# A change to a kernel

A Trainium2 kernel in raw Bass. Each change is traced through the code before it is run; then its result is given, and at the end why.

## The inputs

From the reference program:

~~~python
kernel_name = 'mk_adaln_d1_jaxref_r4_376f7b'
~~~

The reference program's inputs, by name, type and shape:

~~~text
L0_attn_x: float32 [1, 2048, 512]
L0_attn_Q_w: float32 [16, 512, 128]
L0_attn_Q_b: float32 [16, 128]
L0_attn_K_w: float32 [16, 512, 128]
L0_attn_K_b: float32 [16, 128]
L0_attn_V_w: float32 [16, 512, 128]
L0_attn_V_b: float32 [16, 128]
L0_attn_O_w: float32 [16, 128, 512]
L0_attn_O_b: float32 [512]
L0_ffn_Wr: float32 [512, 64]
L0_ffn_router_bias: float32 [64]
L0_ffn_Wg: float32 [64, 512, 128]
L0_ffn_Wu: float32 [64, 512, 128]
L0_ffn_Wd: float32 [64, 128, 512]
L0_ffn_Sg: float32 [2, 512, 512]
L0_ffn_Su: float32 [2, 512, 512]
L0_ffn_Sd: float32 [2, 512, 512]
L0_c: float32 [1, 512]
L0_wmod: float32 [512, 3072]
~~~

## The kernel

This version passes the check below. Parts that the changes do not touch are left out, as marked.

~~~python
from contextlib import ExitStack
import numpy as np
import concourse.bass as bass
from concourse import mybir
F32 = mybir.dt.float32
F32R = mybir.dt.float32r
BF16 = mybir.dt.bfloat16
F16 = mybir.dt.float16
I32 = mybir.dt.int32
U32 = mybir.dt.uint32
ALU = mybir.AluOpType
ACT = mybir.ActivationFunctionType
AX_X = mybir.AxisListType.X
P = 128
class SbufMap:
    def __init__(self, nc, at):
        self.nc, self.at = nc, at
    def place(self, name, shape, dtype):
        size = int(np.prod(shape[1:])) * (2 if dtype in (BF16, F16) else 4)
        t = self.nc.alloc_sbuf_tensor_at(name, list(shape), dtype, offset=self.at)
        self.at += (size + 31) // 32 * 32
        return t
def adaln_block(nc, x, Q_w, Q_b, K_w, K_b, V_w, V_b, O_w, O_b, Wr, router_bias, Wg, Wu, Wd, Sg, Su, Sd,
                c_in, wmod, out):
    _, S, D = x.shape
    H, _, DH = Q_w.shape
    E, _, HE = Wg.shape
    NS, _, HS = Sg.shape
    TOPK = 4
    CAP = 128
    NT = S // P
    DC = D // P
    QB = S // 512
    TB = 4
# ... lines 35 to 41 stand in the diff
    yb_dram = nc.dram_tensor("yb_dram", [E * CAP, D], F32, kind="Internal").ap()
    with ExitStack() as ctx:
        def sem(name):
            return ctx.enter_context(nc.semaphore(name))
# ... lines 46 to 52 stand in the diff
        base = (nc.sbuf_base + 63) // 64 * 64
        keep = SbufMap(nc, base)
        ident = keep.place("ident", [P, P], F32)
        causal = keep.place("causal", [P, TB * P], BF16)
        modT = keep.place("modT", [P, 6 * DC], F32)
        scale_a = keep.place("scale_a", [P, DC], F32)
        scale_b = keep.place("scale_b", [P, DC], F32)
        ga_bc = keep.place("ga_bc", [P, D], F32)
# ... lines 61 to 72 stand in the diff
        rinv = keep.place("rinv", [P, TB], F32)
        c_col = keep.place("c_col", [P, DC], F32)
        c_exp = keep.place("c_exp", [P, DC], F32)
        c_sig = keep.place("c_sig", [P, DC], F32)
# ... lines 77 to 105 stand in the diff
        p_hi16 = a.place("p_hi16", [P, QB, TB, 512], F16)
# ... lines 107 to 113 left out
        h_tmp = pre.place("h_tmp", [P, DC, 512], F32)
# ... lines 115 to 122 left out
        HH = TB
# ... lines 124 to 131 stand in the diff
        a_early = SbufMap(nc, w_at).place("a_early", [P, EARLY, HH, P], F32)
# ... lines 133 to 143 left out
        h2T_lo = SbufMap(nc, exps_at).place("h2T_lo", [P, DC, S], F32R)
# ... lines 145 to 151 stand in the diff
        h2_tmp = f.place("h2_tmp", [P, 512], F32)
# ... lines 153 to 223 left out
        raw_landed = [sem(f"raw_landed_{n}") for n in "qkv"]
        consts = sem("consts")
        c_step = sem("c_step")
        c_act = sem("c_act")
        mod_mm, mod_out = sem("mod_mm"), sem("mod_out")
        dve_step = sem("dve_step")
        pool_step = sem("pool_step")
        pool_waited, sp_waited, dve_waited = sem("pool_waited"), sem("sp_waited"), sem("dve_waited")
# ... lines 232 to 241 stand in the diff
        rsum_scaled, rinv_ready = sem("rsum_scaled"), sem("rinv_ready")
# ... lines 243 to 245 left out
        at_ready, at_stored = sem("at_ready"), sem("at_stored")
# ... lines 247 to 269 left out
        xb_turned, xbT_ready = sem("xb_turned"), sem("xbT_ready")
# ... lines 271 to 277 stand in the diff
        NG = len(order)
# ... lines 279 to 281 left out
        def nth(kind, j, h):
            return h * NG + (G[kind, j] + 1)
# ... lines 284 to 287 left out
        def strips_before(j):
            return sum(units(i) for i in range(j))
# ... lines 290 to 301 left out
        NSTRIP = strips_before(QB)
# ... lines 303 to 311 left out
        TU = H // HH
# ... lines 313 to 331 left out
        SUMS = [strip[2], pv, gen[0], gen[1]]
# ... lines 333 to 344 left out
        def _(sp):
            def wait_alone(semaphore, value):
                sp.wait_ge(semaphore, value)
                sp.sem_inc(sp_waited, 1)
# ... lines 349 to 369 left out
            def load_weights(h):
                for n in range(3):
                    sp.wait_ge(w_split, h * 3 + (n + 1))
                    sp.dma_start(raw[n][:], w_dram[n][bass.ds(h + 1, 1)].rearrange("o p c d -> (o p) c d")
                                 ).then_inc(raw_landed[n], 16)
# ... lines 375 to 403 left out
            def store_at(h, j):
                wait_alone(at_ready, h * QB + (j + 2))
                sp.dma_start(at_dram[bass.ds(h, 1), :, 512 * j:512 * j + 512].rearrange("o p s -> (o p) s"), at_f[:]
                             ).then_inc(at_stored, 16)
            def stage(h, j, prev, nxt):
                if j == 0:
# ... lines 410 to 423 stand in the diff
                if hd < WOS:
                    sp.wait_ge(w_split, 3 * H)
                else:
                    sp.wait_ge(wo_split, hd - WOS + 1)
# ... lines 428 to 550 left out
        def _(pool):
            steps = [0]
            def link(ins):
                steps[0] += 1
                ins.then_inc(pool_step, 1)
                pool.wait_ge(pool_step, steps[0])
            def wait_alone(semaphore, value):
                pool.wait_ge(semaphore, value)
                pool.sem_inc(pool_waited, 1)
            link(nc.gpsimd.memset(ident[:], 0.0))
            nc.gpsimd.affine_select(out=ident[:], in_=ident[:], compare_op=ALU.not_equal, fill=1.0, base=0,
                                    pattern=[[-1, P]], channel_multiplier=1).then_inc(consts, 1)
            diagonal = causal[:, (TB - 1) * P:TB * P]
            link(nc.gpsimd.memset(causal[:], 0.0))
# ... lines 565 to 570 stand in the diff
                link(nc.gpsimd.tensor_scalar(veps[:, tiles], meanvar[:, tiles, 1], EPS, None, ALU.add))
                nc.gpsimd.tensor_tensor(rstd[:, tiles], veps[:, tiles], neghalf[:, tiles], ALU.pow
                                        ).then_inc(ln_rstd, 1)
            def ln_lo(b):
# ... lines 575 to 622 stand in the diff
                nc.gpsimd.tensor_tensor(wo_part(1, hd), wo_raw(hd), wo_part(0, hd).bitcast(F32), ALU.subtract
                                        ).then_inc(wo_split, 1)
            pool.wait_ge(ob_landed, 16)
            nc.gpsimd.tensor_tensor(gob[:], ga_bc[:], gob[:], ALU.mult).then_inc(gob_ready, 1)
# ... lines 627 to 652 left out
            with pool.Fori(0, E // EX) as g:
                for i in range(EX):
# ... lines 655 to 657 left out
                    nc.gpsimd.indirect_dma_start(
                        out=xb[:, i, :], out_offset=None, in_=n2_dram,
                        in_offset=bass.IndirectOffsetOnAxis(ap=tok_now[:, i:i + 1], axis=0)).then_inc(xb_landed[i], 16)
            for i in range(EX):
                pool.wait_ge(yb_stored[i], 16 * (E // EX + 1))
# ... lines 663 to 675 stand in the diff
            nc.scalar.activation(c_exp[:], c_col[:], ACT.Exp, scale=-1.0).then_inc(c_act, 1)
            def ln_modulate(b):
                for ch in range(DC):
                    act.wait_ge(ln_turned, DC * b + ch + 1)
# ... lines 680 to 709 stand in the diff
                    for g in range(min(j, prev[1]) + 1):
                        act.wait_ge(p_turned[slot_of(prev[1], g)], slot_turned(prev[1], g, prev[0]))
                act.wait_ge(rinv_ready, h * NT + (TB * j + t + 1))
                row = exps[:, t, 0:512 * (j + 1)].rearrange("p (g c) -> p g c", c=512)
                nc.scalar.activation(p_hi16[:, 0:j + 1, t, :], row, ACT.Copy, scale=rinv[:, t:t + 1]).then_inc(p_hi, 1)
            def attended(h, j):
                act.wait_ge(pv_group, summed(j, j, h))
                act.wait_ge(at_stored, h * (16 * QB) + 16 * (j + 1))
                act.wait_ge(at_scaled, h * 2 + 2)
# ... lines 719 to 737 stand in the diff
                    exp_row(h, j, 2)
                    exp_row(h, j, 3)
                    gen_hi_of("q", nxt[1], nxt[0])
                    gen_hi_of("k", nxt[1], nxt[0])
                    for t in range(TB):
                        probs_hi(h, j, prev, t)
                else:
                    probs_hi(h, j, prev, 0)
                    probs_hi(h, j, prev, 1)
                    exp_row(h, j, 2)
                    exp_row(h, j, 3)
                    probs_hi(h, j, prev, 2)
                    probs_hi(h, j, prev, 3)
                if prev is not None:
                    attended(*prev)
                if j == 0:
# ... lines 754 to 764 stand in the diff
# ... lines 765 to 772 left out
            with act.Fori(0, H - 1) as h:
# ... lines 774 to 780 stand in the diff
# ... lines 781 to 785 left out
            h, j, prev = H - 1, QB - 1, (H - 1, QB - 2)
# ... lines 787 to 895 left out
        def _(dve):
            steps = [0]
            def link(ins):
                steps[0] += 1
                ins.then_inc(dve_step, 1)
                dve.wait_ge(dve_step, steps[0])
# ... lines 902 to 928 left out
            def scale_of(first, dst):
                link(nc.vector.tensor_scalar(dst[:], modT[:, first:first + DC], 1.0, None, ALU.add))
                dve.sem_inc(mod_out, 1)
# ... lines 932 to 937 left out
            def gen_out_of(kind, j, h):
# ... lines 939 to 963 stand in the diff
                for ch in range(j + 1):
                    u = strips_before(j) + t * (j + 1) + ch
# ... lines 966 to 982 stand in the diff
                nc.vector.tensor_scalar(rsum_small[:, t:t + 1], rsum[:, t:t + 1], 1.0 / PSCALE, None, ALU.mult
                                        ).then_inc(rsum_scaled, 1)
                dve.wait_ge(rsum_scaled, n)
                nc.vector.reciprocal(rinv[:, t:t + 1], rsum_small[:, t:t + 1]).then_inc(rinv_ready, 1)
            def probs_lo(h, j, t):
                dve.wait_ge(p_hi, h * NT + (TB * j + t + 1))
# ... lines 989 to 998 stand in the diff
                if j == 1:
                    gen_out_of("v", 1, h)
                if j == 0:
                    row_inverse(h, j, 2)
                    row_inverse(h, j, 3)
                    gen_out_of("q", nxt[1], nxt[0])
                    gen_out_of("k", nxt[1], nxt[0])
                    probs_lo(h, j, 0)
                    probs_lo(h, j, 1)
                else:
                    probs_lo(h, j, 0)
# ... lines 1010 to 1015 stand in the diff
                    hn, jn = nxt
# ... lines 1017 to 1035 stand in the diff
            dve.wait_ge(mod_mm, 2)
# ... lines 1037 to 1049 stand in the diff
            gen_out_of("q", 0, 0)
# ... lines 1051 to 1056 left out
            dve.sem_inc(mod_out, 1)
            dve.wait_ge(mod_mm, 6)
# ... lines 1059 to 1071 stand in the diff
            with dve.Fori(0, H - 1) as h:
# ... lines 1073 to 1079 stand in the diff
                nc.vector.tensor_tensor(h2T_lo[:, ch, cols], h2_tmp[:], h2T_hi[:, ch, cols].bitcast(F32),
                                        ALU.subtract).then_inc(ln_split, 1)
# ... lines 1082 to 1107 left out
            def out_tile(i):
# ... lines 1109 to 1116 left out
                nc.vector.tensor_tensor(acc[:, i, :], o_tmp[:], acc[:, i, :], ALU.add).then_inc(o_summed, 1)
            h, j = H - 1, QB - 1
# ... lines 1119 to 1124 stand in the diff
            probs_lo(h, j, 0)
# ... lines 1126 to 1217 left out
                dve.wait_ge(dve_step, steps[0])
# ... lines 1219 to 1225 stand in the diff
                    nc.vector.max_index(idx[:, t, :], vals[:, t, :], scores[:, t, :]).then_inc(dve_step, 1)
# ... lines 1227 to 1308 left out
            def combine_beside(step):
                if step not in COMBINE:
                    return
# ... lines 1312 to 1318 stand in the diff
                    dve.sem_inc(gath_free, 1)
# ... lines 1320 to 1324 left out
        def _(pe):
# ... lines 1326 to 1344 left out
            def project(kind, j, h):
# ... lines 1346 to 1350 left out
                if j == 0:
                    pe.wait_ge(w_split, h * 3 + (n + 1))
                for ch in range(DC):
                    cols = slice(512 * j, 512 * j + 512)
# ... lines 1355 to 1370 stand in the diff
                    last = matmul3(o[:, 0:w], qT_hi[:, rows], qT_lo[:, rows], kT_hi[:, cols], kT_lo[:, cols],
                                   True, True)
                    last.then_inc(strip_done, 1)
            def sum_values(h, j):
                pe.wait_ge(at_ready, h * QB + (j + 1))
                pe.wait_ge(v_turned, h * (16 * QB) + 16 * (j + 1))
                for g in range(j + 1):
                    slot = slot_of(j, g)
                    pe.wait_ge(p_turned[slot], slot_turned(j, g, h))
                    for kt in range(TB):
                        t0 = kt if g == j else 0
                        out = pv[:, P * t0:512].rearrange("p (t q) -> p t q", q=P)
                        last = matmul3(out, v16[:, g, 0, kt, :], v16[:, g, 1, kt, :], pT[:, slot, 0, t0:TB, kt, :],
                                       pT[:, slot, 1, t0:TB, kt, :], g == 0 and kt == 0, g == j and kt == TB - 1)
                    last.then_inc(pv_group, 1)
            def ln2_turn(b, ch):
# ... lines 1387 to 1389 left out
                if b == QB - 1 and ch >= 2:
                    pe.wait_ge(ln_mod, n - 1)
                for t in range(TB):
# ... lines 1393 to 1418 stand in the diff
            pe.wait_ge(mod_landed[0], 16)
# ... lines 1420 to 1428 stand in the diff
            pe.wait_ge(mod_landed[2], 16)
            pe.wait_ge(mod_out, 1)
            mod_rows(pv, 0)
            pe.wait_ge(mod_out, 3)
# ... lines 1433 to 1440 stand in the diff
            stage(0, 0, None, (0, 1))
            with pe.Fori(0, H - 1) as h:
# ... lines 1443 to 1449 stand in the diff
                    sum_values(H - 1, QB - 1)
                if i >= GENS:
                    pe.wait_ge(o_out, i - GENS + 1)
# ... lines 1453 to 1643 left out
~~~

## The check

Each version is built for the chip and then run in the instruction-level simulator with its race detector on. The run must end, and the outputs must be finite and agree with the reference within bounds. A version can fail by a data race, a semaphore race, a deadlock, NaN or inf, wrong values, a read of memory that it has not written, or a refusal by the build. The simulator fills memory that was never written with NaN and refuses most reads of bytes that still belong to an earlier tile.

## Change 1, to the kernel above

~~~diff
--- before.py
+++ after.py
@@ -35,7 +35,10 @@
     SC = NS * HS // P
     EPS = 1e-5
     SCALE = float(DH) ** -0.5
-    MASKED = -1e5 / SCALE
+    MASKED = -1e36
+    H_TOP, W_TOP = 2.0 ** 6, 2.0 ** 9
+    S_TOP = H_TOP * W_TOP
+    LOGIT = SCALE * W_TOP * W_TOP / (S_TOP * S_TOP)
     assert DH == P and HE == P and D == 512 and CAP == P and S <= 2048
     n2_dram = nc.dram_tensor("n2_dram", [S, D], F32, kind="Internal").ap()
     at_dram = nc.dram_tensor("at_dram", [H, P, S], F32, kind="Internal").ap()
@@ -46,7 +49,7 @@
         def bank(name):
             return ctx.enter_context(nc.psum_tensor(name, [P, 512], F32))
         STRIPS, GENS, PTS = 4, 3, 4
-        PSCALE, VMOST = 2.0 ** 14, 2.0 ** 14
+        PSCALE = 2.0 ** 14
         strip = [bank(f"strip{i}") for i in range(STRIPS)]
         gen = [bank(f"gen{i}") for i in range(GENS)]
         pv = bank("pv")
@@ -61,12 +64,16 @@
         gb_bc = keep.place("gb_bc", [P, D], F32)
         biasT = keep.place("biasT", [P, 3 * H], F32)
         bias_now = keep.place("bias_now", [P, 3], F32)
+        logit_next = keep.place("logit_next", [P, 2], F32)
+        logit_now = keep.place("logit_now", [P, 2], F32)
+        bias_s = keep.place("bias_s", [P, 2], F32)
         stats = keep.place("stats", [P, NT, 6], F32)
         meanvar = keep.place("meanvar", [P, NT, 2], F32)
         rstd = keep.place("rstd", [P, NT], F32)
         veps = keep.place("veps", [P, NT], F32)
         neghalf = keep.place("neghalf", [P, NT], F32)
         cmax = keep.place("cmax", [P, TB, QB], F32)
+        cmin = keep.place("cmin", [P, TB, QB], F32)
         nbias = keep.place("nbias", [P, TB], F32)
         rsum = keep.place("rsum", [P, TB], F32)
         rsum_small = keep.place("rsum_small", [P, TB], F32)
@@ -77,29 +84,48 @@
         sc_col = keep.place("sc_col", [P, DC], F32)
         h_most = keep.place("h_most", [P, DC], F32)
         shift_most = keep.place("shift_most", [P, DC], F32)
-        h_most_bf = keep.place("h_most_bf", [P, DC], BF16)
         v_most = keep.place("v_most", [P, 1], F32)
-        v_scale = keep.place("v_scale", [P, 1], F32)
         at_scale = keep.place("at_scale", [P, 1], F32)
         at_bias = keep.place("at_bias", [P, 1], F32)
         a = SbufMap(nc, keep.at)
         hT_at = a.at
-        hT_hi = a.place("hT_hi", [P, DC, S], F32R)
-        hT_lo = a.place("hT_lo", [P, DC, S], F32R)
-        w_at = a.at
-        w_hi_t = [a.place(f"w{n}_hi", [P, DC, P], F32R) for n in "qkv"]
-        w_lo_t = [a.place(f"w{n}_lo", [P, DC, P], F32R) for n in "qkv"]
+        hT_hi = a.place("hT_hi", [P, DC, S], F16)
+        hT_lo = a.place("hT_lo", [P, DC, S], F16)
+        w_abs = a.place("w_abs", [P, 3, DC, P], BF16)
+        w_pair = a.place("w_pair", [P, 3, 2, P], BF16)
+        w_one = a.place("w_one", [P, 3, P], BF16)
+        b_diag = a.place("b_diag", [P, 3, P], BF16)
+        w_sum = a.place("w_sum", [P, 3, P], BF16)
+        h_rows = a.place("h_rows", [P, DC, P], BF16)
+        bound = a.place("bound", [P, 3, P], F32)
+        fac = a.place("fac", [P, 3, P], F32)
+        fac_tmp = a.place("fac_tmp", [P, 3, P], F32)
+        sizesT = a.place("sizesT", [P, 3 * H], F32)
+        sizes_now = a.place("sizes_now", [P, 3], F32)
+        ones_w = a.place("ones_w", [P, P], BF16)
+        h_bound = a.place("h_bound", [P, DC], F32)
+        h_part = a.place("h_part", [P, DC], F32)
+        mod_scale = a.place("mod_scale", [P, DC], F32)
+        mod_shift = a.place("mod_shift", [P, DC], F32)
+        qk_sum = a.place("qk_sum", [P, 1], F32)
+        qk_inv = a.place("qk_inv", [P, 1], F32)
+        fac_col = a.place("fac_col", [P, 3], F32)
+        assert a.at <= hT_at + 2 * DC * S * 4
+        a.at = w_at = hT_at + 2 * DC * S * 4
+        w_hi_t = [a.place(f"w{n}_hi", [P, DC, P], F16) for n in "qkv"]
+        w_lo_t = [a.place(f"w{n}_lo", [P, DC, P], F16) for n in "qkv"]
+        a.at = w_at + 6 * DC * P * 4
         raw = [a.place(f"w{n}_raw", [P, DC, P], F32) for n in "qkv"]
         kqv_at = a.at
-        kT_hi = a.place("kT_hi", [P, S], F32R)
-        kT_lo = a.place("kT_lo", [P, S], F32R)
-        qT_hi = a.place("qT_hi", [P, 512], F32R)
-        qT_lo = a.place("qT_lo", [P, 512], F32R)
-        v16_at = a.at
+        kT_hi = a.place("kT_hi", [P, S], F16)
+        kT_lo = a.place("kT_lo", [P, S], F16)
+        qT_hi = a.place("qT_hi", [P, 512], F16)
+        qT_lo = a.place("qT_lo", [P, 512], F16)
+        a.at = v16_at = kqv_at + 2 * (S + 512) * 4
         v16 = a.place("v16", [P, QB, 2, TB, P], F16)
         vT16 = a.place("vT16", [P, 2, 512], F16)
         at_f = a.place("at_f", [P, 512], F32)
-        wv_abs = a.place("wv_abs", [P, DC, P], BF16)
+        a.at += DC * P * 2
         exps_at = a.at
         exps = a.place("exps", [P, TB, S], F32)
         halves_at = a.at
@@ -124,8 +150,10 @@
         AUS, AFS = 4, 2
         WOS = len(raw)
         assert H == QB * DC and D == 512
+        wo = SbufMap(nc, hT_at).place("wo", [P, H, 2, D], F32R)
+        assert hT_at + H * 2 * D * 4 <= w_at
         def wo_part(part, hd):
-            return (hT_hi, hT_lo)[part][:, hd % DC, D * (hd // DC):D * (hd // DC) + D]
+            return wo[:, (hd + H // 2) % H, part, :]
         def wo_raw(hd):
             return raw[hd % WOS][:].rearrange("p c d -> p (c d)")
         EARLY = 6
@@ -145,7 +173,7 @@
         assert exps_at + DC * S * 4 <= halves_at
         assert halves_at + DC * S * 4 <= pT_at
         EX = 4
-        GATHS, GATHERS_OUT = 4, 3
+        GATHS = 4
         f = SbufMap(nc, w_at)
         n2 = f.place("n2", [P, 1, TB, D], F32)
         o_tmp = f.place("o_tmp", [P, D], F32)
@@ -232,10 +260,11 @@
         tile_stat = sem("tile_stat")
         ln_stats, ln_rstd, ln_norm = sem("ln_stats"), sem("ln_rstd"), sem("ln_norm")
         ln_turned, ln_mod, ln_split = sem("ln_turned"), sem("ln_mod"), sem("ln_split")
-        exps_clear = sem("exps_clear")
-        w_hi, w_split, bias_ready = sem("w_hi"), sem("w_split"), sem("bias_ready")
-        abs_ready, v_bound, at_scaled = sem("abs_ready"), sem("v_bound"), sem("at_scaled")
-        v_scaled_half, v_scaled, abs_half = sem("v_scaled_half"), sem("v_scaled"), sem("abs_half")
+        w_step, w_split, bias_ready = sem("w_step"), sem("w_split"), sem("bias_ready")
+        h_bounded, w_featured, abs_ready = sem("h_bounded"), sem("w_featured"), sem("abs_ready")
+        sum_step, w_summed, w_bounds, bound_out = sem("sum_step"), sem("w_summed"), sem("w_bounds"), sem("bound_out")
+        fac_step, fac_ready = sem("fac_step"), sem("fac_ready")
+        cols_ready, at_scaled = sem("cols_ready"), sem("at_scaled")
         gen_done, gen_hi, gen_out = sem("gen_done"), sem("gen_hi"), sem("gen_out")
         strip_done, strip_out = sem("strip_done"), sem("strip_out")
         row_logits, row_probs = sem("row_logits"), sem("row_probs")
@@ -271,7 +300,7 @@
         e_gu, e_silu, e_h = sem("e_gu"), sem("e_silu"), sem("e_h")
         e_down, yb_ready = sem("e_down"), sem("yb_ready")
         yb_stored = [sem(f"yb_stored{i}") for i in range(EX)]
-        g_landed = [[sem(f"g_landed{i}_{k}") for k in range(TOPK)] for i in range(GATHS)]
+        g_landed = [[sem(f"g_landed{i}_{k}") for k in range(2)] for i in range(GATHS)]
         gath_free, combined = sem("gath_free"), sem("combined")
         out_stored = sem("out_stored")
         order = [(kind, j) for j in range(QB) for kind in "qkv"]
@@ -410,14 +439,13 @@
                     turn_values(h, 0, h)
                 turn_first_rows(h, j)
                 turn_last_rows(h, j)
-                if j == 1:
-                    load_weights(h)
                 if prev is not None:
                     store_at(*prev)
                 if nxt is not None and nxt[1] > 1:
                     turn_values(*nxt, nxt[0])
             stage(0, 0, None, (0, 1))
             with sp.Fori(0, H - 1) as h:
+                load_weights(h)
                 for hh, j, prev, nxt in stages(h, False):
                     stage(hh, j, prev, nxt)
             def load_wo(hd):
@@ -565,6 +593,7 @@
             nc.gpsimd.affine_select(out=diagonal, in_=diagonal, compare_op=ALU.is_ge, fill=MASKED, base=0,
                                     pattern=[[-1, P]], channel_multiplier=1).then_inc(consts, 1)
             nc.gpsimd.memset(neghalf[:], -0.5).then_inc(consts, 1)
+            nc.gpsimd.memset(ones_w[:], 1.0).then_inc(consts, 1)
             def ln_scales(base, b):
                 pool.wait_ge(ln_stats, base + TB * b + TB)
                 tiles = slice(TB * b, TB * b + TB)
@@ -575,48 +604,72 @@
                 for ch in range(DC):
                     pool.wait_ge(ln_mod, DC * b + ch + 1)
                     cols = slice(512 * b, 512 * b + 512)
-                    nc.gpsimd.tensor_tensor(hT_lo[:, ch, cols], h_tmp[:, ch, :], hT_hi[:, ch, cols].bitcast(F32),
+                    nc.gpsimd.tensor_tensor(hT_lo[:, ch, cols], h_tmp[:, ch, :], hT_hi[:, ch, cols],
                                             ALU.subtract).then_inc(ln_split, 1)
-            def split_lo(n, h):
-                pool.wait_ge(w_hi, h * 3 + (n + 1))
-                nc.gpsimd.tensor_tensor(w_lo_t[n][:], raw[n][:], w_hi_t[n][:].bitcast(F32), ALU.subtract
-                                        ).then_inc(w_split, 1)
-            def value_weight_sizes(h):
-                wait_alone(w_hi, h * 3 + 3)
-                wait_alone(v_bound, h + 1)
-                nc.gpsimd.tensor_scalar(wv_abs[:], raw[2][:], 0.0, 2.0, ALU.max, ALU.mult).then_inc(abs_half, 1)
-                pool.wait_ge(abs_half, h + 1)
-                nc.gpsimd.tensor_tensor(wv_abs[:], wv_abs[:], raw[2][:], ALU.subtract).then_inc(abs_ready, 1)
+            def by_feature(n):
+                return nc.gpsimd.tensor_tensor(raw[n][:], raw[n][:], h_bound[:].unsqueeze(2).to_broadcast([P, DC, P]),
+                                               ALU.mult)
             def take_bias(h):
-                src = biasT[:].rearrange("p (n h) -> p n h", n=3)[:, :, bass.ds(h, 1)].rearrange("p n o -> p (n o)")
-                nc.gpsimd.tensor_copy(bias_now[:], src).then_inc(bias_ready, 1)
-            pool.sem_inc(v_bound, 1)
-            pool.wait_ge(consts, 3)
+                for now, src in ((bias_now, biasT), (sizes_now, sizesT)):
+                    rows = src[:].rearrange("p (n h) -> p n h", n=3)[:, :, bass.ds(h, 1)].rearrange("p n o -> p (n o)")
+                    ins = nc.gpsimd.tensor_copy(now[:], rows)
+                ins.then_inc(bias_ready, 1)
+            def sizes_of_bias(out):
+                return nc.gpsimd.tensor_tensor(out[:], ident[:].unsqueeze(1).to_broadcast([P, 3, P]),
+                                               sizes_now[:].unsqueeze(2).to_broadcast([P, 3, P]), ALU.mult)
+            def split(n, h):
+                wait_alone(fac_ready, h + 1)
+                nc.gpsimd.tensor_tensor(raw[n][:], raw[n][:], fac[:, n:n + 1, :].to_broadcast([P, DC, P]), ALU.mult
+                                        ).then_inc(w_step, 1)
+                wait_alone(w_step, h * 6 + (2 * n + 1))
+                nc.gpsimd.tensor_copy(w_hi_t[n][:], raw[n][:]).then_inc(w_step, 1)
+                wait_alone(w_step, h * 6 + (2 * n + 2))
+                nc.gpsimd.tensor_tensor(w_lo_t[n][:], raw[n][:], w_hi_t[n][:], ALU.subtract).then_inc(w_split, 1)
+            def prepare(h):
+                for n in range(3):
+                    wait_alone(raw_landed[n], h * 16 + 16)
+                    by_feature(n).then_inc(w_featured, 1)
+                wait_alone(at_scaled, h * 2 + 2)
+                wait_alone(cols_ready, h)
+                take_bias(h)
+                wait_alone(bias_ready, h + 1)
+                wait_alone(w_summed, h)
+                sizes_of_bias(b_diag).then_inc(sum_step, 1)
+                wait_alone(abs_ready, h + 1)
+                nc.gpsimd.tensor_tensor(w_pair[:], w_abs[:, :, 0:2, :], w_abs[:, :, 2:4, :], ALU.add).then_inc(sum_step, 1)
+                wait_alone(sum_step, h * 3 - 1)
+                nc.gpsimd.tensor_tensor(w_one[:], w_pair[:, :, 0, :], w_pair[:, :, 1, :], ALU.add).then_inc(sum_step, 1)
+                wait_alone(sum_step, h * 3)
+                wait_alone(w_bounds, h)
+                nc.gpsimd.tensor_tensor(w_sum[:], w_one[:], b_diag[:], ALU.add).then_inc(w_summed, 1)
+                wait_alone(gen_done, nth("v", QB - 1, h - 1))
+                for n in range(3):
+                    split(n, h)
+            pool.wait_ge(consts, 4)
             ln_scales(0, 0)
             pool.wait_ge(mod_out, 1)
-            nc.gpsimd.tensor_copy(bias_now[:], biasT[:].rearrange("p (n h) -> p n h", n=3)[:, :, 0]
-                                  ).then_inc(bias_ready, 1)
+            take_bias(0)
+            pool.wait_ge(bias_ready, 1)
+            sizes_of_bias(w_sum).then_inc(w_summed, 1)
             ln_scales(0, 1)
-            split_lo(0, 0)
-            split_lo(1, 0)
-            value_weight_sizes(0)
-            split_lo(2, 0)
+            pool.wait_ge(h_bounded, 1)
+            pool.wait_ge(abs_ready, 1)
+            for n in range(3):
+                by_feature(n).then_inc(w_featured, 1)
+            pool.wait_ge(w_featured, 3)
+            split(0, 0)
             ln_lo(0)
+            split(1, 0)
             ln_scales(0, 2)
             ln_scales(0, 3)
             ln_lo(1)
+            split(2, 0)
             ln_lo(2)
             ln_lo(3)
-            pool.wait_ge(ln_split, NT)
-            nc.gpsimd.memset(exps[:], 0.0).then_inc(exps_clear, 1)
             with pool.Fori(0, H - 1) as h:
-                split_lo(0, h + 1)
-                split_lo(1, h + 1)
-                value_weight_sizes(h + 1)
-                split_lo(2, h + 1)
-                take_bias(h + 1)
+                prepare(h + 1)
             for hd in range(H):
-                pool.wait_ge(gen_done, nth("v", hd // DC, H - 1))
+                pool.wait_ge(gen_done, nth("v", 0 if hd < H // 2 else QB - 1, H - 1))
                 pool.wait_ge(wo_landed[hd % WOS], 16 * (hd // WOS + 1))
                 nc.gpsimd.tensor_copy(wo_part(0, hd), wo_raw(hd)).then_inc(wo_hi_ready, 1)
                 pool.wait_ge(wo_hi_ready, hd + 1)
@@ -663,13 +716,13 @@
             for t in range(NT):
                 pool.wait_ge(gath_free, t + 1)
                 for k in range(TOPK):
-                    n = t * TOPK + k - GATHERS_OUT
-                    if n >= 0:
-                        pool.wait_ge(g_landed[n // TOPK % GATHS][n % TOPK], 16 * (n // (TOPK * GATHS) + 1))
+                    n = 2 * t + k // 2 - 1
+                    if k % 2 == 0 and n >= 0:
+                        pool.wait_ge(g_landed[n // 2 % GATHS][n % 2], 32 * (n // (2 * GATHS) + 1))
                     nc.gpsimd.indirect_dma_start(
                         out=gath[t % GATHS][:, k, :], out_offset=None, in_=yb_dram,
                         in_offset=bass.IndirectOffsetOnAxis(ap=slot_u[:, t, k:k + 1], axis=0)
-                    ).then_inc(g_landed[t % GATHS][k], 16)
+                    ).then_inc(g_landed[t % GATHS][k // 2], 16)
         @block.scalar
         def _(act):
             act.wait_ge(c_landed, 16)
@@ -680,30 +733,33 @@
                     if b >= 1:
                         act.wait_ge(ln_split, DC * (b - 1) + ch + 1)
                     nc.scalar.activation(hT_hi[:, ch, 512 * b:512 * b + 512], strip[ch][:], ACT.Identity,
-                                         bias=modT[:, ch:ch + 1], scale=scale_a[:, ch:ch + 1])
+                                         bias=mod_shift[:, ch:ch + 1], scale=mod_scale[:, ch:ch + 1])
                     nc.scalar.activation(h_tmp[:, ch, :], strip[ch][:], ACT.Identity,
-                                         bias=modT[:, ch:ch + 1], scale=scale_a[:, ch:ch + 1]).then_inc(ln_mod, 1)
-            def split_hi(n):
-                nc.scalar.activation(w_hi_t[n][:], raw[n][:], ACT.Copy).then_inc(w_hi, 1)
+                                         bias=mod_shift[:, ch:ch + 1], scale=mod_scale[:, ch:ch + 1]).then_inc(ln_mod, 1)
+            def weight_sizes(h):
+                act.wait_ge(w_summed, h)
+                for n in range(3):
+                    act.wait_ge(w_featured, h * 3 + (n + 1))
+                    ins = nc.scalar.activation(w_abs[:, n], raw[n][:], ACT.Abs)
+                ins.then_inc(abs_ready, 1)
             def gen_hi_of(kind, j, h):
                 act.wait_ge(gen_done, nth(kind, j, h))
                 src = bank_of(kind, j)
                 if kind == "q":
-                    act.wait_ge(bias_ready, h + 1)
-                    ins = nc.scalar.activation(qT_hi[:], src[:], ACT.Identity, bias=bias_now[:, 0:1])
+                    act.wait_ge(cols_ready, h + 1)
+                    ins = nc.scalar.activation(qT_hi[:], src[:], ACT.Identity, bias=bias_s[:, 0:1])
                 elif kind == "k":
                     ins = nc.scalar.activation(kT_hi[:, 512 * j:512 * j + 512], src[:], ACT.Identity,
-                                               bias=bias_now[:, 1:2])
+                                               bias=bias_s[:, 1:2])
                 else:
-                    act.wait_ge(v_scaled, h + 1)
                     if not (isinstance(h, int) and h == 0 and j == 0):
                         act.wait_ge(v_turned, h * (16 * QB) + 16 * j)
-                    ins = nc.scalar.activation(vT16[:, 0, :], src[:], ACT.Copy, scale=v_scale[:, 0:1])
+                    ins = nc.scalar.activation(vT16[:, 0, :], src[:], ACT.Copy)
                 ins.then_inc(gen_hi, 1)
             def exp_row(h, j, t):
                 act.wait_ge(row_logits, h * NT + (TB * j + t + 1))
                 row = exps[:, t, 0:(TB * j + t + 1) * P]
-                nc.scalar.activation(row, row, ACT.Exp, bias=nbias[:, t:t + 1],
+                nc.scalar.activation(row, row, ACT.Exp, bias=nbias[:, t:t + 1], scale=logit_now[:, 0:1],
                                      accum_out=rsum[:, t:t + 1]).then_inc(row_probs, 1)
             def probs_hi(h, j, prev, t):
                 if t == 0 and prev is not None:
@@ -719,19 +775,13 @@
                 nc.scalar.activation(at_f[:], pv[:], ACT.Identity, bias=at_bias[:, 0:1], scale=at_scale[:, 0:1]
                                      ).then_inc(at_ready, 1)
             def take_at_scale(h):
-                act.wait_ge(v_scaled, h + 1)
+                act.wait_ge(cols_ready, h + 1)
                 act.wait_ge(bias_ready, h + 1)
                 act.wait_ge(at_ready, h * QB + 1)
-                nc.scalar.activation(at_scale[:], v_most[:], ACT.Copy, scale=1.0 / PSCALE).then_inc(at_scaled, 1)
+                nc.scalar.activation(at_scale[:], v_most[:], ACT.Copy, scale=W_TOP / (S_TOP * PSCALE)
+                                     ).then_inc(at_scaled, 1)
                 nc.scalar.activation(at_bias[:], bias_now[:, 2:3], ACT.Copy).then_inc(at_scaled, 1)
-            def stage(h, j, prev, nxt):
-                if nxt is not None and nxt[1] == 0:
-                    act.wait_ge(gen_out, nth("v", QB - 1, h) + GENS)
-                    for n in range(3):
-                        act.wait_ge(raw_landed[n], h * 16 + 32)
-                        if n == 2:
-                            act.wait_ge(abs_ready, h + 1)
-                        split_hi(n)
+            def stage(h, j, prev, nxt, weights=True):
                 exp_row(h, j, 0)
                 exp_row(h, j, 1)
                 if j == 0:
@@ -754,11 +804,15 @@
                     take_at_scale(h)
                     gen_hi_of("v", nxt[1], nxt[0])
                 elif nxt is not None:
-                    for kind in "qkv":
-                        gen_hi_of(kind, nxt[1], nxt[0])
+                    gen_hi_of("q", nxt[1], nxt[0])
+                    gen_hi_of("k", nxt[1], nxt[0])
+                    if j == 1 and weights:
+                        weight_sizes(h + 1)
+                    gen_hi_of("v", nxt[1], nxt[0])
             for n in range(3):
                 act.wait_ge(raw_landed[n], 16)
-                split_hi(n)
+                ins = nc.scalar.activation(w_abs[:, n], raw[n][:], ACT.Abs)
+            ins.then_inc(abs_ready, 1)
             act.sem_inc(at_ready, 1)
             act.sem_inc(at_stored, 16)
             act.wait_ge(mod_out, 2)
@@ -774,7 +828,7 @@
                 for hh, j, prev, nxt in stages(h, False):
                     stage(hh, j, prev, nxt)
             for hh, j, prev, nxt in stages(H - 1, True)[0:2]:
-                stage(hh, j, prev, nxt)
+                stage(hh, j, prev, nxt, weights=False)
             def take_a(u):
                 if u < EARLY:
                     act.wait_ge(a_early_landed[u], 16)
@@ -939,25 +993,47 @@
                 src = bank_of(kind, j)
                 dve.wait_ge(gen_hi, nth(kind, j, h))
                 if kind == "q":
-                    ins = nc.vector.scalar_tensor_tensor(qT_lo[:], src[:], bias_now[:, 0:1], qT_hi[:].bitcast(F32),
-                                                         ALU.add, ALU.subtract)
+                    ins = nc.vector.scalar_tensor_tensor(qT_lo[:], src[:], bias_s[:, 0:1], qT_hi[:], ALU.add,
+                                                         ALU.subtract)
                 elif kind == "k":
                     cols = slice(512 * j, 512 * j + 512)
-                    ins = nc.vector.scalar_tensor_tensor(kT_lo[:, cols], src[:], bias_now[:, 1:2],
-                                                         kT_hi[:, cols].bitcast(F32), ALU.add, ALU.subtract)
+                    ins = nc.vector.scalar_tensor_tensor(kT_lo[:, cols], src[:], bias_s[:, 1:2], kT_hi[:, cols],
+                                                         ALU.add, ALU.subtract)
                 else:
-                    ins = nc.vector.scalar_tensor_tensor(vT16[:, 1, :], src[:], v_scale[:, 0:1], vT16[:, 0, :],
-                                                         ALU.mult, ALU.subtract)
+                    ins = nc.vector.tensor_tensor(vT16[:, 1, :], src[:], vT16[:, 0, :], ALU.subtract)
                 ins.then_inc(gen_out, 1)
-            def value_scale(h, src):
-                dve.wait_ge(v_bound, h + 2)
-                dve.wait_ge(at_scaled, h * 2 + 2)
-                nc.vector.tensor_scalar(v_most[:], src, 1e-30, 1.0 / VMOST, ALU.max, ALU.mult).then_inc(v_scaled_half, 1)
-                dve.wait_ge(v_scaled_half, h + 1)
-                nc.vector.reciprocal(v_scale[:], v_most[:]).then_inc(v_scaled, 1)
             def wait_alone(semaphore, value):
                 dve.wait_ge(semaphore, value)
                 dve.sem_inc(dve_waited, 1)
+            def factors(h, src):
+                wait_alone(w_bounds, h + 1)
+                nc.vector.tensor_scalar(bound[:], src, 1.0 / W_TOP, 1e-15, ALU.mult, ALU.add).then_inc(bound_out, 1)
+                wait_alone(bound_out, h + 1)
+                wait_alone(w_split, h * 3)
+                nc.vector.tensor_tensor(fac_tmp[:, 0, :], bound[:, 0, :], bound[:, 1, :], ALU.mult).then_inc(fac_step, 1)
+                for n in (0, 2):
+                    nc.vector.reciprocal(fac[:, n, :], bound[:, n, :])
+                wait_alone(fac_step, h * 5 + 1)
+                nc.vector.tensor_reduce(qk_sum[:], fac_tmp[:, 0, :], AX_X, ALU.add).then_inc(fac_step, 1)
+                wait_alone(fac_step, h * 5 + 2)
+                nc.vector.reciprocal(qk_inv[:], qk_sum[:]).then_inc(fac_step, 1)
+                for n, sign in enumerate((1.0, -1.0)):
+                    nc.vector.tensor_scalar(logit_next[:, n:n + 1], qk_sum[:], sign * LOGIT, None, ALU.mult)
+                wait_alone(fac_step, h * 5 + 3)
+                nc.vector.tensor_scalar(fac[:, 1, :], bound[:, 0, :], qk_inv[:, 0:1], None, ALU.mult
+                                        ).then_inc(fac_ready, 1)
+            def factor_columns(h):
+                wait_alone(fac_ready, h + 1)
+                nc.vector.tensor_tensor(fac_tmp[:], fac[:], ident[:].unsqueeze(1).to_broadcast([P, 3, P]), ALU.mult
+                                        ).then_inc(fac_step, 1)
+                wait_alone(fac_step, h * 5 + 4)
+                nc.vector.tensor_reduce(fac_col[:], fac_tmp[:], AX_X, ALU.add).then_inc(fac_step, 1)
+                nc.vector.tensor_copy(logit_now[:], logit_next[:])
+                wait_alone(fac_step, h * 5 + 5)
+                wait_alone(bias_ready, h + 1)
+                wait_alone(at_scaled, h * 2 + 2)
+                nc.vector.scalar_tensor_tensor(bias_s[:], bias_now[:, 0:2], H_TOP, fac_col[:, 0:2], ALU.mult, ALU.mult)
+                nc.vector.reciprocal(v_most[:], fac_col[:, 2:3]).then_inc(cols_ready, 1)
             def score_row(h, j, t):
                 if j == 1:
                     dve.wait_ge(p_lo, h * NT + (t + 1))
@@ -966,17 +1042,17 @@
                     w = 512 if ch < j else (t + 1) * P
                     if ch < j:
                         dve.wait_ge(strip_done, h * NSTRIP + (u + 1))
-                        nc.vector.tensor_scalar(exps[:, t, 512 * ch:512 * ch + w], strip[u % STRIPS][:, 0:w], SCALE,
+                        nc.vector.tensor_scalar(exps[:, t, 512 * ch:512 * ch + w], strip[u % STRIPS][:, 0:w], 1.0,
                                                 None, ALU.mult, ALU.max, accum_out=cmax[:, t, ch:ch + 1]
                                                 ).then_inc(strip_out, 1)
                     else:
                         wait_alone(strip_done, h * NSTRIP + (u + 1))
                         nc.vector.tensor_tensor_reduce(exps[:, t, 512 * ch:512 * ch + w], strip[u % STRIPS][:, 0:w],
-                                                       causal[:, TB * P - w:TB * P], SCALE, -3e38, ALU.add, ALU.max,
+                                                       causal[:, TB * P - w:TB * P], 1.0, -3e38, ALU.add, ALU.max,
                                                        cmax[:, t, ch:ch + 1]).then_inc(strip_out, 1)
                 dve.wait_ge(strip_out, h * NSTRIP + (STRIPS + u + 1))
-                nc.vector.tensor_reduce(nbias[:, t:t + 1], cmax[:, t, 0:j + 1], AX_X, ALU.max, negate=True
-                                        ).then_inc(row_logits, 1)
+                nc.vector.tensor_scalar(cmin[:, t, 0:j + 1], cmax[:, t, 0:j + 1], logit_now[:, 1:2], None, ALU.mult,
+                                        ALU.min, accum_out=nbias[:, t:t + 1]).then_inc(row_logits, 1)
             def row_inverse(h, j, t):
                 n = h * NT + (TB * j + t + 1)
                 dve.wait_ge(row_probs, n)
@@ -989,10 +1065,12 @@
                 row = exps[:, t, 0:512 * (j + 1)].rearrange("p (g c) -> p g c", c=512)
                 nc.vector.scalar_tensor_tensor(p_lo16[:, 0:j + 1, t, :], row, rinv[:, t:t + 1], p_hi16[:, 0:j + 1, t, :],
                                                ALU.mult, ALU.subtract).then_inc(p_lo, 1)
-            def stage(h, j, nxt):
+            def stage(h, j, nxt, weights=True):
                 score_row(h, j, 0)
                 score_row(h, j, 1)
                 row_inverse(h, j, 0)
+                if j == QB - 1:
+                    gen_out_of("v", QB - 1, h)
                 score_row(h, j, 2)
                 row_inverse(h, j, 1)
                 score_row(h, j, 3)
@@ -1010,6 +1088,8 @@
                     row_inverse(h, j, 2)
                     probs_lo(h, j, 1)
                     row_inverse(h, j, 3)
+                    if j == QB - 1:
+                        factor_columns(h + 1)
                 probs_lo(h, j, 2)
                 probs_lo(h, j, 3)
                 if nxt is not None:
@@ -1017,19 +1097,21 @@
                     if j > 0:
                         gen_out_of("q", jn, hn)
                         gen_out_of("k", jn, hn)
-                    if jn == 0:
-                        value_scale(hn, pv[:, 0:1])
-                    if jn != 1:
+                    if j == 2 and weights:
+                        factors(h + 1, bounds)
+                    if jn in (0, 2):
                         gen_out_of("v", jn, hn)
             def ln_stat_of(b):
                 dve.wait_ge(x_landed[b], 16)
                 ln_stat(0, b, x_sb)
+            bounds = strip[STRIPS - 1][:, 0:3 * P].rearrange("p (n d) -> p n d", n=3)
             def normalise_x(b):
                 if b >= 2:
                     dve.wait_ge(ln_turned, DC * (b - 2) + DC)
                 ln_normalise(0, b, x_sb, n1[:, b % 2])
             dve.wait_ge(mod_mm, 1)
-            nc.vector.tensor_copy(biasT[:], pv[:, 0:3 * H]).then_inc(mod_out, 1)
+            link(nc.vector.tensor_copy(biasT[:], pv[:, 0:3 * H]))
+            nc.vector.scalar_tensor_tensor(sizesT[:], biasT[:], -1.0, biasT[:], ALU.mult, ALU.max).then_inc(mod_out, 1)
             ln_stat_of(0)
             ln_stat_of(1)
             normalise_x(0)
@@ -1037,13 +1119,21 @@
             columns(0, gen[0])
             dve.wait_ge(mod_mm, 3)
             columns(DC, gen[1])
-            scale_of(DC, scale_a)
+            link(nc.vector.tensor_scalar(scale_a[:], modT[:, DC:2 * DC], 1.0, None, ALU.add))
+            link(nc.vector.scalar_tensor_tensor(h_most[:], scale_a[:], -1.0, scale_a[:], ALU.mult, ALU.max))
+            link(nc.vector.scalar_tensor_tensor(shift_most[:], modT[:, 0:DC], -1.0, modT[:, 0:DC], ALU.mult, ALU.max))
+            link(nc.vector.scalar_tensor_tensor(h_bound[:], h_most[:], float(D) ** 0.5, shift_most[:], ALU.mult, ALU.add))
+            link(nc.vector.tensor_scalar(h_bound[:], h_bound[:], 1e-30, None, ALU.max))
+            link(nc.vector.reciprocal(h_part[:], h_bound[:]))
+            nc.vector.scalar_tensor_tensor(mod_scale[:], h_part[:], H_TOP, scale_a[:], ALU.mult, ALU.mult)
+            link(nc.vector.scalar_tensor_tensor(mod_shift[:], h_part[:], H_TOP, modT[:, 0:DC], ALU.mult, ALU.mult))
+            dve.sem_inc(mod_out, 1)
+            nc.vector.tensor_copy(h_rows[:], h_bound[:].unsqueeze(2).to_broadcast([P, DC, P])).then_inc(h_bounded, 1)
             dve.sem_inc(gen_out, GENS)
             dve.sem_inc(at_scaled, 2)
             normalise_x(1)
-            link(nc.vector.scalar_tensor_tensor(h_most[:], scale_a[:], -1.0, scale_a[:], ALU.mult, ALU.max))
-            link(nc.vector.scalar_tensor_tensor(shift_most[:], modT[:, 0:DC], -1.0, modT[:, 0:DC], ALU.mult, ALU.max))
-            link(nc.vector.scalar_tensor_tensor(h_most_bf[:], h_most[:], float(D) ** 0.5, shift_most[:], ALU.mult, ALU.add))
+            factors(0, gen[2][:, 0:3 * P].rearrange("p (n d) -> p n d", n=3))
+            factor_columns(0)
             ln_stat_of(2)
             ln_stat_of(3)
             normalise_x(2)
@@ -1059,13 +1149,11 @@
             columns(4 * DC, gen[2])
             scale_of(4 * DC, scale_b)
             gen_out_of("k", 0, 0)
-            value_scale(0, gen[2][:, 0:1])
             dve.wait_ge(mod_mm, 7)
             gate(pv[:], gb_bc)
             gen_out_of("v", 0, 0)
             dve.wait_ge(mod_out, 5)
             dve.wait_ge(ln_split, NT)
-            dve.wait_ge(exps_clear, 1)
             dve.sem_inc(strip_out, STRIPS)
             dve.sem_inc(pv_group, GROUPS)
             stage(0, 0, (0, 1))
@@ -1073,7 +1161,7 @@
                 for hh, j, prev, nxt in stages(h, False):
                     stage(hh, j, nxt)
             for hh, j, prev, nxt in stages(H - 1, True)[0:2]:
-                stage(hh, j, nxt)
+                stage(hh, j, nxt, weights=False)
             def ln2_lo(b, ch):
                 dve.wait_ge(ln_mod, NT + DC * b + ch + 1)
                 cols = slice(512 * b, 512 * b + 512)
@@ -1119,6 +1207,7 @@
             score_row(h, j, 0)
             score_row(h, j, 1)
             row_inverse(h, j, 0)
+            gen_out_of("v", QB - 1, h)
             score_row(h, j, 2)
             row_inverse(h, j, 1)
             score_row(h, j, 3)
@@ -1219,7 +1308,7 @@
             def route_experts(s):
                 m = tiles_of(s)
                 if s == 0:
-                    dve.wait_ge(consts, 6)
+                    dve.wait_ge(consts, 7)
                     link(nc.vector.tensor_copy(iota_f[:], iota_i[:]))
                 for t in range(half * s, half * s + half):
                     steps[0] += 1
@@ -1312,7 +1401,8 @@
                 dve.wait_ge(down_out, OUT_AFTER + step // (SC - AFTER0) * TB)
                 for t in COMBINE[step]:
                     for k in range(TOPK):
-                        dve.wait_ge(g_landed[t % GATHS][k], (t // GATHS + 1) * 16)
+                        if k % 2 == 0:
+                            dve.wait_ge(g_landed[t % GATHS][k // 2], (t // GATHS + 1) * 32)
                         link(nc.vector.scalar_tensor_tensor(acc[:, t, :], gath[t % GATHS][:, k, :], w_top[:, t, k:k + 1],
                                                             acc[:, t, :], ALU.mult, ALU.add))
                     dve.sem_inc(combined, 1)
@@ -1355,16 +1445,16 @@
                     last = matmul3(o[:], w_hi_t[n][:, ch, :], w_lo_t[n][:, ch, :],
                                    hT_hi[:, ch, cols], hT_lo[:, ch, cols], ch == 0, ch == DC - 1)
                 last.then_inc(gen_done, 1)
-            def value_bound(h, o):
-                pe.wait_ge(abs_ready, h + 1)
-                for ch in range(DC):
-                    last = nc.tensor.matmul(o, wv_abs[:, ch, :], h_most_bf[:, ch:ch + 1], start=ch == 0,
-                                            stop=ch == DC - 1)
-                last.then_inc(v_bound, 1)
-            def score(h, j):
+            def weight_bounds(h, o):
+                pe.wait_ge(w_summed, h + 1)
+                nc.tensor.matmul(o[:, 0:3 * P], ones_w[:], w_sum[:].rearrange("p n d -> p (n d)"), start=True, stop=True
+                                 ).then_inc(w_bounds, 1)
+            def score(h, j, weights=True):
                 pe.wait_ge(gen_out, nth("k", j, h) + GENS)
                 for n, (t, ch, w) in enumerate(score_units(j)):
                     u = strips_before(j) + n
+                    if j == QB - 1 and n == STRIPS - 1 and weights:
+                        pe.wait_ge(bound_out, h + 2)
                     pe.wait_ge(strip_out, h * NSTRIP + (u + 1))
                     o = strip[u % STRIPS]
                     rows, cols = slice(P * t, P * t + P), slice(512 * ch, 512 * ch + w)
@@ -1393,26 +1483,23 @@
                     last = nc.tensor.transpose(ln2_bank(b, ch)[:, P * t:P * t + P], n2[:, 0, t, P * ch:P * ch + P],
                                                ident[:])
                 last.then_inc(ln_turned, 1)
-            def stage(h, j, prev, nxt):
-                score(h, j)
+            def stage(h, j, prev, nxt, weights=True):
+                score(h, j, weights)
                 if j == 0:
                     project("q", *reversed(nxt))
                     project("k", *reversed(nxt))
                 if prev is not None:
-                    hp, jp = prev
-                    if jp == QB - 1:
-                        pe.wait_ge(v_scaled, hp + 2)
-                    sum_values(hp, jp)
+                    sum_values(*prev)
+                if j == 2 and weights:
+                    pe.wait_ge(strip_out, h * NSTRIP + (STRIPS + strips_before(3)))
+                    weight_bounds(h + 1, strip[STRIPS - 1])
                 if nxt is not None:
                     hn, jn = nxt
                     if j > 0:
                         project("q", jn, hn)
                         project("k", jn, hn)
-                    if jn == 0:
-                        pe.wait_ge(at_ready, hn * QB)
-                        value_bound(hn, pv[:, 0:1])
                     project("v", jn, hn)
-            pe.wait_ge(consts, 3)
+            pe.wait_ge(consts, 4)
             pe.wait_ge(rows_landed, 48)
             nc.tensor.transpose(pv[:, 0:3 * H], bias_rows[:], ident[0:3 * H, 0:3 * H]).then_inc(mod_mm, 1)
             pe.wait_ge(c_step, 1)
@@ -1420,9 +1507,18 @@
             mod_rows(gen[0], 0)
             mod_rows(gen[1], 1)
             ln_turn(0)
+            pe.wait_ge(h_bounded, 1)
+            pe.wait_ge(abs_ready, 1)
+            for ch in range(DC):
+                nc.tensor.matmul(gen[2][:, 0:3 * P].rearrange("p (n d) -> p n d", n=3), h_rows[:, ch, :],
+                                 w_abs[:, :, ch, :], start=ch == 0, stop=False)
+            pe.wait_ge(w_summed, 1)
+            nc.tensor.matmul(gen[2][:, 0:3 * P], ones_w[:], w_sum[:].rearrange("p n d -> p (n d)"), start=False,
+                             stop=True).then_inc(w_bounds, 1)
             ln_turn(1)
             project("q", 0, 0)
             pe.wait_ge(mod_landed[1], 16)
+            pe.wait_ge(bound_out, 1)
             mod_rows(gen[2], 2)
             ln_turn(2)
             project("k", 0, 0)
@@ -1433,8 +1529,6 @@
             mod_rows(gen[2], 1)
             ln_turn(3)
             pe.wait_ge(mod_out, 5)
-            value_bound(0, gen[2][:, 0:1])
-            pe.wait_ge(v_scaled, 1)
             project("v", 0, 0)
             pe.wait_ge(mod_landed[3], 16)
             mod_rows(pv, 2)
@@ -1443,7 +1537,7 @@
                 for hh, j, prev, nxt in stages(h, False):
                     stage(hh, j, prev, nxt)
             for hh, j, prev, nxt in stages(H - 1, True):
-                stage(hh, j, prev, nxt)
+                stage(hh, j, prev, nxt, weights=False)
             pe.wait_ge(gen_out, NG * H + GENS)
             for i in range(NT):
                 if i == 2:
~~~

### Trace

**Step 1. Hunks in order.**
- Constants: `MASKED`, `H_TOP`, `W_TOP`, `LOGIT`; `VMOST` goes.
- Keep map: `logit_next`, `logit_now`, `bias_s`, `cmin`.
- `hT`, `w`, `kT` and `qT` become F16. New weight-bound tiles sit in the freed half of the hT region, and `w_at`, `v16_at` and `exps_at` are pinned.
- `wo` is a new F32R view at `hT_at`.
- Semaphores: `exps_clear` and the `v_scaled` family go; `w_featured`, `w_summed`, `w_bounds`, `bound_out`, `fac_step`, `fac_ready` and `cols_ready` arrive. `g_landed` pairs two gathers.
- SP: `load_weights` moves to the loop head.
- Pool: `prepare`, `split`; `memset(exps[:], 0.0)` is deleted.
- ACT: `weight_sizes`, scaled Exp, new `at_scale`.
- DVE: `factors`, `factor_columns`, moved `gen_out_of("v")`; the wait on `exps_clear` is deleted.
- PE: `weight_bounds` into `strip[3]`, and an initial bound in `gen[2]`.

**Step 2. Arithmetic.** With q' = q·H_TOP·fac0 and k' = k·H_TOP·fac1, where fac0 = 1/b0 and fac1 = b0/sum(b0·b1), the score is H_TOP²·qk/qk_sum. The code multiplies by LOGIT·qk_sum, and LOGIT = SCALE/H_TOP². These agree. |q'| ≤ 2^15 fits F16. For v, W_TOP/(S_TOP·PSCALE) is 1/(H_TOP·PSCALE), and `v_most` = 1/fac2, so the scale is undone. -1e36 fits BF16 and remains strongly negative after the logit factor.

**Step 3. Layout.** The constants S = 2048, QB = 4, H = 16 and DC = 4 are consistent with the stage and strip code. hT_hi and hT_lo take 16 KiB each; the bound tiles start at +32 KiB and the assert covers them. `wo` takes 16·2·512·4 = 64 KiB, the whole region. Heads 0 to 7 use slots 8 to 15, which cover `fac` and its neighbours. Could `factor_columns(H-1)` still be reading `fac`? The Pool also waits for `wo_landed`. SP defines and calls `load_wo` after its loop, past the stage of (H-1, 0), whose probabilities come after `factor_columns(H-1)` on DVE. The inner SP waits are left out, but the program order points to safety. Heads 8 to 15 overwrite hT and wait for `nth("v", QB - 1, H - 1)`, the last projection.

**Step 4. Counts.** `fac_step` rises by 5 a head (product, sum, reciprocal, diagonal, column sum), as the waits h*5+1 to h*5+5 expect. `sum_step` for h = 1 goes 1, 2, 3 against waits 2 and 3. `at_scaled` starts at 2 and rises by 2 per head, so `h * 2 + 2` at prepare(1) is met by `take_at_scale(0)`. `w_featured` is 3 before the loop, then 3h+3. `consts` gains one increment, and its waits move from 3 to 4 and from 6 to 7.

**Step 5. Strip bank.** Strips before j=3 are 4+8+12 = 24. `weight_bounds` waits `strip_out` 40h+28, meaning all 24 are drained with the offset of 4. It writes strip[3]; unit 27 is the next user and waits `bound_out, h + 2`. DVE reads it in `factors(h + 1, ...)` at the end of stage 2, before stage 3. No bank overlap appears. In the preamble, `gen[2]` is reused only after `bound_out, 1`.

**Step 6. Cycles.** Trip h=0: SP waits for the three splits of head 0. Pool needs `fac_ready` from DVE, which needs `w_bounds` from PE, then `h_bounded` and `abs_ready`. Nothing there waits on SP. In a middle trip: SP loads h+1, Pool multiplies by feature, ACT sizes at j=1, Pool sums, PE bounds at j=2, DVE factors, then Pool splits after `gen_done` of v, 3, h. The new chain is acyclic. In the last head `weights=False` removes bound work, and the final v drain is restored by `gen_out_of("v", QB - 1, h)`.

**Step 7. Gathers.** Two DMAs add 16 each to one semaphore, and every wait asks for full multiples of 32 per pair use. The Trainium skill warns that intermediate counts identify no bytes; these waits use the full sum, and `gath_free` precedes reuse.

**Step 8. The removed clear.** Who writes all bytes of `exps` that are read? The reader is

`row = exps[:, t, 0:512 * (j + 1)]` in both `probs_hi` and `probs_lo`.

The writers are `score_row`, with `w = 512 if ch < j else (t + 1) * P`, and `exp_row`, in place over `0:(TB * j + t + 1) * P`. For h=0, j=0, t=0, columns 0 to 127 are written and columns 0 to 511 are read: 384 columns have no writer under the name `exps`. At t=1, 256 are missing; at t=3, none. At j=1, t=0, columns 640 to 1023 are missing likewise. Later heads find the previous head's j=3 values, so only early reads are exposed.

Before the change, `nc.gpsimd.memset(exps[:], 0.0)` supplied those bytes, behind `ln_split, NT`; the DVE wait on `exps_clear` ordered it. Both are gone and no printed line replaces them.

**Step 9. Does anything skip those blocks?** `sum_values` uses `t0 = kt if g == j else 0`, so PE does not consume masked probability blocks. That protects the final product, not the ACT and DVE reads, which touch the bytes directly. The old `ln_split` wait suggests that preamble tiles share these bytes; the placement lines are left out. Either the bytes are NaN or they hold an earlier tile's data. Stale x times rinv could also overflow F16, since rinv carries a factor of 2^14.

**Step 10. Weighing.** The arithmetic, counts, strip handoff and cycle check close. The first meeting with trouble is expected in the first `probs_hi(0, 0, ..., 0)`, where ACT reads 384 columns of `exps` with no earlier write under that name. This is independent of schedule. The forecast is a refused read of unwritten or foreign bytes; NaN or inf on the way ranks second. A pass remains possible if the overlaid bytes are finite and their ownership is not enforced, because PE discards those blocks.

Verdict before the run: it reads memory that it has not written, or goes out of bounds (chance of passing: 36 in 100).

### Result

The version read memory that it had not written, or went out of bounds.

~~~text
RuntimeError: Attempt to read data for sbuf tensor exps_118 (id: 75) accessed memory that's potentially conflicting with
  - n1_122 (line 20, 
~~~

## Trying a fix

Steps 8 and 9 found this: the refused `exps_118` bytes still belong to `n1_122`, an overlaid preamble tile; the message is cut after "line 20". The deleted `memset(exps[:], 0.0)` must return, with its wait and signal. `probs_hi` and `probs_lo` share the gap; one clear serves both.

~~~diff
--- before.py
+++ after.py
@@ -261,4 +261,5 @@
         ln_stats, ln_rstd, ln_norm = sem("ln_stats"), sem("ln_rstd"), sem("ln_norm")
         ln_turned, ln_mod, ln_split = sem("ln_turned"), sem("ln_mod"), sem("ln_split")
+        exps_clear = sem("exps_clear")
         w_step, w_split, bias_ready = sem("w_step"), sem("w_split"), sem("bias_ready")
         h_bounded, w_featured, abs_ready = sem("h_bounded"), sem("w_featured"), sem("abs_ready")
@@ -667,4 +668,6 @@
             ln_lo(2)
             ln_lo(3)
+            pool.wait_ge(ln_split, NT)
+            nc.gpsimd.memset(exps[:], 0.0).then_inc(exps_clear, 1)
             with pool.Fori(0, H - 1) as h:
                 prepare(h + 1)
@@ -1155,4 +1158,5 @@
             dve.wait_ge(mod_out, 5)
             dve.wait_ge(ln_split, NT)
+            dve.wait_ge(exps_clear, 1)
             dve.sem_inc(strip_out, STRIPS)
             dve.sem_inc(pv_group, GROUPS)
~~~

The clear runs after the last `ln_lo`, so the preamble tiles are finished, and DVE waits for it before the first `score_row`; ACT follows through `row_logits`. Nothing before the clear needs a score, so no cycle arises. One semaphore returns, while `g_landed` gave up eight. The remaining risk is a second fault, most likely around `wo` taking over the bytes of `fac` and `fac_col`, where the SP order is partly left out. A pass is more likely than not. Chance of passing: 77 in 100.

The patched version passed the check.

The run confirms the cure (not run on a chip): the refused bytes get an owner and zeros before any score. It takes back the dropped clear and keeps the rest of the change. "must return" is too strong: zeroing columns `(t + 1) * P` onward of each group of 512 for t = 0 to 2 would supply the missing bytes; row t=3 lacks none. No hunk was tested alone.

## Why change 1 failed

The deciding rule comes from the check's text: most reads of bytes that still belong to an earlier tile are refused, and this one was, whether or not the product uses the result.

On a chip the outputs would likely survive (not run): `t0 = kt if g == j else 0` keeps PE off those blocks, though the transposes into `pT` are left out.

The trace in hindsight. Step 8 decided it, by the real cause. One sentence there is false: "Later heads find the previous head's j=3 values, so only early reads are exposed". At j=3, t=0 the write stops at column 1663, so columns 1664 to 2047 have no writer in any head of the failing version; only the lower groups are filled by later j. The other counts recomputed hold, including 24 strips, `40h+28`, and five `fac_step` a head. Step 6 is false in "Nothing there waits on SP": ACT's first `abs_ready` comes after `act.wait_ge(raw_landed[n], 16)`, a wait for the first weight load, whose issue is left out. That load must come before SP's loop; the passing run shows that no deadlock follows. Step 9's overlay guess rested on left-out placement lines; the message names such a tile. Step 10's doubt whether ownership is enforced is settled too. S = 2048 in step 3 is inferred, as are the calls of `load_wo` and the waits inside SP's stage helpers that step 3 leans on, and the bank map behind step 5. The printed part of the message names no reader, so step 10's first place, `probs_hi`, is inferred from the code. The patched version passed, so no second fault showed there in the simulator, `wo` over `fac` and `fac_col` included.

To carry over. When a change drops a clear of a tile, whether or not the tile shares bytes with an earlier one, compare the columns every reader spans with the columns its writers fill, for each row and group, even where the extra results are discarded later.
